# A change to a kernel

A Trainium2 kernel in raw Bass. Each change is traced through the code before it is run; then its result is given, and at the end why.

## The inputs

From the reference program:

~~~python
kernel_name = 'mk_dlrm_tower_d1_rec_r8_4de1dd'
~~~

The reference program's inputs, by name, type and shape:

~~~text
dense_ctx: float32 [1024, 16]
ids: int32 [1024, 39]
tbl_0: float32 [1000, 16]
tbl_1: float32 [125000, 16]
tbl_2: float32 [12500, 16]
tbl_3: float32 [12500, 16]
tbl_4: float32 [125000, 16]
tbl_5: float32 [1250, 16]
tbl_6: float32 [1000, 16]
tbl_7: float32 [12500, 16]
tbl_8: float32 [12500, 16]
tbl_9: float32 [125000, 16]
tbl_10: float32 [125000, 16]
tbl_11: float32 [12500, 16]
tbl_12: float32 [1000, 16]
tbl_13: float32 [1250, 16]
tbl_14: float32 [1000, 16]
tbl_15: float32 [125000, 16]
tbl_16: float32 [125000, 16]
tbl_17: float32 [1250, 16]
tbl_18: float32 [12500, 16]
tbl_19: float32 [12500, 16]
tbl_20: float32 [1250, 16]
tbl_21: float32 [1250, 16]
tbl_22: float32 [1250, 16]
tbl_23: float32 [12500, 16]
tbl_24: float32 [1250, 16]
tbl_25: float32 [125000, 16]
tbl_26: float32 [125000, 16]
tbl_27: float32 [125000, 16]
tbl_28: float32 [12500, 16]
tbl_29: float32 [1250, 16]
tbl_30: float32 [12500, 16]
tbl_31: float32 [125000, 16]
tbl_32: float32 [1000, 16]
tbl_33: float32 [1000, 16]
tbl_34: float32 [1250, 16]
tbl_35: float32 [12500, 16]
tbl_36: float32 [125000, 16]
tbl_37: float32 [125000, 16]
tbl_38: float32 [1000, 16]
W_top1: float32 [272, 512]
b_top1: float32 [512]
W_top2: float32 [512, 256]
b_top2: float32 [256]
W_top3: float32 [256, 1]
L0_rec_W0: float32 [128, 1521]
L0_rec_W1: float32 [128, 4992]
~~~

## The kernel

This version passes the check below. Parts that the changes do not touch are left out, as marked.

~~~python
from contextlib import ExitStack
import concourse.bass as bass
from concourse import mybir
F32 = mybir.dt.float32
BF16 = mybir.dt.bfloat16
I32 = mybir.dt.int32
ALU = mybir.AluOpType
ACT = mybir.ActivationFunctionType
P = 128
FIELDS = 39
WIDTH = 16
BATCH = 1024
TILES = BATCH // P
CHUNKS = 4
CB = P // CHUNKS
COLS = WIDTH * CB
BLOCKS = 4
BB = CB // BLOCKS
PARTS = 3
ITEMS = 4
LEFTS = 3
MEMBERS = [(0, 1), (0, 2), (1, 2), (0, 3), (1, 3), (2, 3)]
GROUPS = len(MEMBERS)
FIRST_GROUP = [m * (m - 1) // 2 for m in range(ITEMS)]
PF = PARTS * FIELDS
J = FIELDS + 1
H = 128
HID1, HID2 = 512, 256
M1, M2 = HID1 // P, HID2 // P
HALF = WIDTH // 2
SMALL = 16
SP = 125
DEPTHS = (8, 10)
BATCHES = ((0, 4), (4, 10), (10, 16))
HOTS = 4
HALF_SMALL = SMALL // 2
C_PICK = 0
C_SPREAD = C_PICK + ITEMS * P
C_IDENT = C_SPREAD + J
C_MASK = C_IDENT + P
C_ROWS = C_MASK + BB
C_LEAVE = C_ROWS + sum(DEPTHS)
C_ALL = C_LEAVE + 2
def build(nc, ids, ids_small, tables, consts, w0a, w0b, w0_squares, w1, dense, wt1, wtd, b1, wt2, b2, wt3, out):
    depth = [t.shape[0] // SP for t in tables[0:SMALL]]
    first_slot = [sum(depth[0:f]) for f in range(SMALL + 1)]
    slots = first_slot[SMALL]
    rows_at = [sum(DEPTHS[0:DEPTHS.index(d)]) for d in depth]
    with ExitStack() as ctx:
        def sb(name, shape, dt=F32):
            return ctx.enter_context(nc.sbuf_tensor(name, shape, dt))
        def pb(name):
            return ctx.enter_context(nc.psum_tensor(name, [P, 512], F32))
        def sem(name):
            return ctx.enter_context(nc.semaphore(name))
# ... lines 56 to 59 left out
        emb = sb("emb", [P, 2, FIELDS, WIDTH])
        rest = sb("rest", [P, FIELDS, WIDTH])
        parts = sb("parts", [P, PARTS, FIELDS, WIDTH], BF16)
        cols = sb("cols", [P, P, WIDTH], BF16)
# ... lines 64 to 77 left out
        gram = sb("gram", [P, J, P])
        z2_sb = sb("z2_sb", [P, P])
        dense_sb = sb("dense_sb", [WIDTH, BATCH])
        wtd_sb = sb("wtd_sb", [WIDTH, HID1])
        dense_part = sb("dense_part", [P, M1, BATCH])
        wt1_sb = sb("wt1_sb", [P, 2, HID1])
        b1_sb = sb("b1_sb", [P, M1])
        wt2_sb = sb("wt2_sb", [P, M1, HID2])
        b2_sb = sb("b2_sb", [P, M2])
        wt3_sb = sb("wt3_sb", [P, M2])
        hid1_sum = sb("hid1_sum", [P, M1, P])
        hid1 = sb("hid1", [P, M1, P])
        hid2 = sb("hid2", [P, M2, P])
# ... lines 91 to 106 left out
        x1_ps = [pb("x1_ps0"), pb("x1_ps1")]
        gram_ps = [pb("gram_ps0"), pb("gram_ps1")]
        spread_ps = pb("spread_ps")
        misc_ps = pb("misc_ps")
# ... lines 111 to 124 left out
        w0_ready = sem("w0_ready")
        dense_done = sem("dense_done")
        dense_copied = sem("dense_copied")
        rows_ready = sem("rows_ready")
        rows_seen = sem("rows_seen")
        gathered = [sem("gathered0"), sem("gathered1")]
        emb_read = sem("emb_read")
        split_step = sem("split_step")
        split_done = sem("split_done")
        turned = sem("turned")
        cols_copied = sem("cols_copied")
        cols_copied_2 = sem("cols_copied_2")
        picked = sem("picked")
        left_copied = sem("left_copied")
        pairs_done = sem("pairs_done")
        squares_step = sem("squares_step")
        squares_rested = sem("squares_rested")
        squares_done = sem("squares_done")
        ws_step = sem("ws_step")
# ... lines 144 to 148 left out
        gram_copied = sem("gram_copied")
        z2_done = sem("z2_done")
        z2_copied = sem("z2_copied")
        hid1_done = sem("hid1_done")
        hid1_added = sem("hid1_added")
        hid1_ready = sem("hid1_ready")
        hid2_done = sem("hid2_done")
        hid2_ready = sem("hid2_ready")
        score_done = sem("score_done")
        score_copied = sem("score_copied")
        stored = sem("stored")
        block = ctx.enter_context(nc.Block())
        def turned_view(bank):
            return bank[0:PF, :].bitcast(BF16).rearrange("p (d b) -> p b d", b=P)
        @block.sync
        def _(sp):
            sp.dma_start(ids_sb[:], ids).then_inc(ids_loaded, 16)
            sp.dma_start(ids_rep, ids_small.to_broadcast([P, SMALL * P])).then_inc(ids_rep_loaded, 16)
            sp.dma_start(consts_sb[:], consts).then_inc(consts_loaded, 16)
            for n, (lo, hi) in enumerate(BATCHES):
                for f in range(lo, hi):
                    sp.dma_start(small_tab[0:SP, first_slot[f]:first_slot[f + 1], :],
                                 tables[f].rearrange("(p m) d -> p m d", p=SP)).then_inc(small_loaded[n], 16)
                if n == 0:
                    for dst, src in ((dense_sb[:], dense), (wtd_sb[:], wtd), (b1_sb[:], b1)):
                        sp.dma_start(dst, src).then_inc(dense_loaded, 16)
            for dst, src in ((w0[:], w0a), (w0_other[:], w0b), (ws[0:PF], w0_squares)):
                sp.dma_start(dst, src).then_inc(w0_loaded, 16)
            sp.dma_start(w1_sb[:], w1).then_inc(w1_loaded, 16)
            for dst, src in ((wt1_sb[:], wt1), (wt2_sb[:], wt2), (b2_sb[:], b2), (wt3_sb[:], wt3)):
                sp.dma_start(dst, src).then_inc(mlp_loaded, 16)
            sp.wait_ge(score_copied, TILES)
            sp.dma_start(out, y_sb[:]).then_inc(stored, 16)
            sp.wait_ge(stored, 16)
        @block.gpsimd
        def _(pool):
            def gather(k, parity, fields=range(FIELDS)):
                nc.gpsimd.tensor_copy(rows_now[:, parity:parity + 1, :], ids_sb[:, bass.ds(k, 1), :]
                                      ).then_inc(rows_ready, 1)
                pool.wait_ge(rows_ready, k + 1)
                pool.sem_inc(rows_seen, 1)
                for f in fields:
                    pool.indirect_dma_start(
                        out=emb[:, parity, f, :], out_offset=None, in_=tables[f],
                        in_offset=bass.IndirectOffsetOnAxis(ap=rows_now[:, parity, f:f + 1], axis=0),
                    ).then_inc(gathered[parity], 16)
            pool.wait_ge(ids_loaded, 16)
            gather(0, 0, range(SMALL, FIELDS))
            gather(1, 1)
            with pool.Fori(1, TILES // 2) as pair:
                k = 2 * pair
                pool.wait_ge(emb_read, k - 1)
                gather(k, 0)
                pool.wait_ge(emb_read, k)
                gather(k + 1, 1)
        @block.scalar
        def _(act):
            def small_batch_part(n, a):
                lo, hi = (first_slot[f] for f in BATCHES[n])
                if a == 0:
                    act.wait_ge(small_loaded[n], 16 * (BATCHES[n][1] - BATCHES[n][0]))
                else:
                    act.wait_ge(small_rested, 2 * n + 1)
                src = (small_tab, small_rest)[a]
                nc.scalar.copy(small_parts[0:SP, lo:hi, a, :], src[0:SP, lo:hi, :]).then_inc(small_step, 1)
            def copy_small(bank):
                act.wait_ge(hot_used, HALF_SMALL * (bank + 1))
                f = HALF_SMALL * bank
                nc.scalar.copy(parts[:, :, f:f + HALF_SMALL, :],
                               gram_ps[bank][:, 0:HALF_SMALL * PARTS * WIDTH].rearrange(
                                   "p (f a d) -> p a f d", a=PARTS, d=WIDTH)).then_inc(small_copied, 1)
            def copy_dense(steps):
                act.wait_ge(dense_loaded, 48)
                for n in steps:
                    m, half = n // 2, n % 2
                    act.wait_ge(dense_done, n + 1)
                    nc.scalar.activation(dense_part[:, m, half * 512:half * 512 + 512], x1_ps[n % 2][:],
                                         ACT.Identity, bias=b1_sb[:, m:m + 1]).then_inc(dense_copied, 1)
            def copy_cols(k):
                act.wait_ge(turned, 2 * k + 1)
                nc.scalar.copy(cols[0:PF, :, 0:HALF], turned_view(spread_ps)).then_inc(cols_copied, 1)
            def copy_left(c, which, first=False):
                for a in which:
                    act.wait_ge(picked, ITEMS * c + a + 1)
                    if a == 0 and not first:
                        act.wait_ge(pairs_done, ITEMS * c)
                    nc.scalar.copy(left[:, a, :], pick_ps[a % 2][:]).then_inc(left_copied, 1)
            def squares_copy(c, a):
                if a == 0:
                    act.wait_ge(pairs_done, ITEMS * c + 1)
                else:
                    act.wait_ge(squares_rested, c + 1)
                nc.scalar.copy(squares_part[0:PF, a, :], (squares, squares_rest)[a][0:PF]).then_inc(squares_step, 1)
            def copy_x1(c, first=False):
                act.wait_ge(x1_done, c + 1)
                if not first:
                    act.wait_ge(gram_done, BLOCKS * c)
                return c
            def copy_x1_of(bank, c, first=False):
                copy_x1(c, first)
                nc.scalar.copy(x1_sb[:], x1_ps[bank][:].rearrange("p (q i) -> p q i", i=H)
                               ).then_inc(x1_copied, 1)
            def copy_gram(k, s, q):
                act.wait_ge(gram_done, BLOCKS * (CHUNKS * k + s) + q + 1)
                b = s * CB + q * BB
                nc.scalar.copy(gram[:, :, b:b + BB],
                               gram_ps[q % 2][:, 0:J * BB].rearrange("p (j b) -> p j b", b=BB)
                               ).then_inc(gram_copied, 1)
            def copy_z2(k):
                act.wait_ge(z2_done, k + 1)
                nc.scalar.copy(z2_sb[:], misc_ps[:, 0:P]).then_inc(z2_copied, 1)
            def relu_hid1(k, first=False):
                act.wait_ge(hid1_added, k + 1)
                if not first:
                    act.wait_ge(hid2_done, k)
                nc.scalar.activation(hid1[:], hid1_sum[:], ACT.Relu).then_inc(hid1_ready, 1)
            def relu_hid2(k, first=False):
                act.wait_ge(hid2_done, k + 1)
                if not first:
                    act.wait_ge(score_done, k)
                for m in range(M2):
                    nc.scalar.activation(hid2[:, m, :], misc_ps[:, m * P:(m + 1) * P], ACT.Relu,
                                         bias=b2_sb[:, m:m + 1]).then_inc(hid2_ready, 1)
            def copy_score(k):
                act.wait_ge(score_done, k + 1)
                nc.scalar.copy(y_sb[:, bass.ds(k * P, P)], misc_ps[0:1, 0:P]).then_inc(score_copied, 1)
            def tile(k, first=False, second=False, last=False):
                for s in range(CHUNKS):
                    c = CHUNKS * k + s
                    grams = not (first and s == 0)
                    gk, gs = (k - 1, CHUNKS - 1) if s == 0 else (k, s - 1)
                    if grams:
                        copy_x1_of(gs % 2, c - 1, first=first and s == 1)
                    if s == 1 and not first:
                        act.wait_ge(hid1_done, k)
                    if s == 2 and not first:
                        relu_hid1(k - 1, first=second)
                    if s < 3:
                        copy_left(c + 1, (0, 1))
                        squares_copy(c + 1, 0)
                        for q in range(BLOCKS):
                            if q == 2:
                                squares_copy(c + 1, 1)
                                copy_left(c + 1, (2,))
                            if grams:
                                copy_gram(gk, gs, q)
                            if s == 2 and q == 2 and not first:
                                relu_hid2(k - 1, first=second)
                        if s == 0 and not first:
                            copy_z2(k - 1)
                    elif last:
                        for q in range(BLOCKS):
                            copy_gram(gk, gs, q)
                    else:
                        copy_cols(k + 1)
                        copy_gram(gk, gs, 0)
                        copy_left(c + 1, (0, 1))
                        squares_copy(c + 1, 0)
                        for q in range(1, BLOCKS):
                            copy_gram(gk, gs, q)
                        squares_copy(c + 1, 1)
                        copy_left(c + 1, (2,))
                    if s == 3 and not first:
                        copy_score(k - 1)
            act.wait_ge(ids_rep_loaded, 16)
            nc.scalar.copy(ids_f16, ids_rep.rearrange("p (f b) -> p f b", b=P)).then_inc(small_step, 1)
            act.wait_ge(consts_loaded, 16)
            nc.scalar.copy(row_numbers, consts_sb[:, C_ROWS:C_LEAVE, None].to_broadcast([P, sum(DEPTHS), P])
                           ).then_inc(small_step, 1)
# ... lines 318 to 325 left out
            small_batch_part(2, 1)
            copy_dense(range(5, 7))
            copy_small(0)
            copy_small(1)
            copy_dense(range(7, 8))
            act.wait_ge(constants_ready, 3)
            copy_cols(0)
            copy_left(0, (0, 1), first=True)
            squares_copy(0, 0)
            squares_copy(0, 1)
            copy_left(0, (2,), first=True)
            act.wait_ge(mlp_loaded, 64)
            tile(0, first=True)
            tile(1, second=True)
            with act.Fori(2, TILES - 1) as k:
                tile(k)
            tile(TILES - 1, last=True)
            end = TILES - 1
            copy_x1_of((CHUNKS - 1) % 2, CHUNKS * TILES - 1)
            for q in range(BLOCKS):
                copy_gram(end, CHUNKS - 1, q)
            copy_z2(end)
            relu_hid1(end)
            relu_hid2(end)
            copy_score(end)
        @block.vector
        def _(dve):
            def split(k, parity, first=False):
                at = SMALL if first else 0
                e, rest_e = emb[:, parity, at:, :], rest[:, at:, :]
                part = [parts[:, a, at:, :] for a in range(PARTS)]
                dve.wait_ge(gathered[parity], 8 * FIELDS * (k + 2 - parity) - (16 * SMALL if parity == 0 else 0))
                if not first:
                    dve.wait_ge(turned, 2 * k)
                nc.vector.tensor_copy(part[0], e).then_inc(split_step, 1)
                dve.wait_ge(split_step, 2 * k + 1)
                nc.vector.tensor_tensor(rest_e, e, part[0], ALU.subtract).then_inc(emb_read, 1)
            def split_rest(k, first=False):
                at = SMALL if first else 0
                rest_e, part = rest[:, at:, :], [parts[:, a, at:, :] for a in range(PARTS)]
                dve.wait_ge(emb_read, k + 1)
                nc.vector.tensor_copy(part[1], rest_e).then_inc(split_step, 1)
                dve.wait_ge(split_step, 2 * k + 2)
                nc.vector.tensor_tensor(part[2], rest_e, part[1], ALU.subtract).then_inc(split_done, 1)
            def small_rests(n, step):
                lo, hi = (first_slot[f] for f in BATCHES[n])
                rest_n, tab_n = small_rest[0:SP, lo:hi, :], small_tab[0:SP, lo:hi, :]
                part = [small_parts[0:SP, lo:hi, a, :] for a in range(PARTS)]
                dve.wait_ge(small_step, 2 + 2 * n + step + 1)
                if step == 0:
                    dve.wait_ge(small_loaded[n], 16 * (BATCHES[n][1] - BATCHES[n][0]))
                    nc.vector.tensor_tensor(rest_n, tab_n, part[0], ALU.subtract).then_inc(small_rested, 1)
                else:
                    nc.vector.tensor_tensor(part[2], rest_n, part[1], ALU.subtract).then_inc(small_rested, 1)
            def one_hot(f):
                if f >= HOTS:
                    dve.wait_ge(hot_used, f - HOTS + 1)
                nc.vector.tensor_tensor(hot[0:SP, f % HOTS, 0:depth[f], :],
                                        ids_f16[0:SP, f:f + 1, :].to_broadcast([SP, depth[f], P]),
                                        row_numbers[0:SP, rows_at[f]:rows_at[f] + depth[f], :],
                                        ALU.is_equal).then_inc(hot_done, 1)
            def copy_cols(k):
                dve.wait_ge(turned, 2 * k + 2)
                nc.vector.tensor_copy(cols[0:PF, :, HALF:WIDTH], turned_view(misc_ps)).then_inc(cols_copied_2, 1)
            def multiply(c, buf, m):
                dve.wait_ge(picked, ITEMS * c + m + 1)
                dve.wait_ge(left_copied, LEFTS * c + min(m + 1, LEFTS))
                if m == 0:
                    nc.vector.tensor_tensor(squares[:], pick_ps[0][:], left[:, 0, :], ALU.mult).then_inc(pairs_done, 1)
                else:
                    at = FIRST_GROUP[m]
                    nc.vector.tensor_tensor(pairs[:, buf, at:at + m, :],
                                            pick_ps[m % 2][:, None, :].to_broadcast([P, m, COLS]),
                                            left[:, 0:m, :], ALU.mult).then_inc(pairs_done, 1)
            def squares_leave(c, first=False):
                dve.wait_ge(squares_step, 2 * c + 1)
                if not first:
                    dve.wait_ge(squares_done, c)
                nc.vector.scalar_tensor_tensor(squares_rest[0:PF], squares_part[0:PF, 0, :],
                                               consts_sb[0:PF, C_LEAVE:C_LEAVE + 1], squares[0:PF],
                                               ALU.mult, ALU.add).then_inc(squares_rested, 1)
            def squares_place(c, buf):
                dve.wait_ge(squares_step, 2 * c + 2)
                nc.vector.scalar_tensor_tensor(square_parts[0:PF, buf, :], squares_part[0:PF, 1, :],
                                               consts_sb[0:PF, C_LEAVE + 1:C_LEAVE + 2], squares_rest[0:PF],
                                               ALU.mult, ALU.add).then_inc(squares_done, 1)
            def split_ws():
                nc.vector.tensor_copy(ws_parts[0:PF, 0, :], ws[0:PF]).then_inc(ws_step, 1)
                dve.wait_ge(ws_step, 1)
                nc.vector.tensor_tensor(ws_rest[0:PF], ws[0:PF], ws_parts[0:PF, 0, :], ALU.subtract).then_inc(ws_step, 1)
                dve.wait_ge(ws_step, 2)
                nc.vector.tensor_copy(ws_parts[0:PF, 1, :], ws_rest[0:PF]).then_inc(ws_step, 1)
                dve.wait_ge(ws_step, 3)
                nc.vector.tensor_tensor(ws_parts[0:PF, 2, :], ws_rest[0:PF], ws_parts[0:PF, 1, :], ALU.subtract
                                        ).then_inc(ws_step, 1)
            def diagonal(c, buf, first=False):
                dve.wait_ge(spread_done, c + 1)
                if not first:
                    dve.wait_ge(gram_done, BLOCKS * (c - 1))
                e = spread_ps[:, 0:BLOCKS * J].rearrange("p (q j) -> p q j", j=J)
                nc.vector.tensor_tensor(
                    spread_e[:, buf], e[:, :, :, None].to_broadcast([P, BLOCKS, J, BB]),
                    consts_sb[:, None, None, C_MASK:C_ROWS].to_broadcast([P, BLOCKS, J, BB]),
                    ALU.mult).then_inc(diag_done, 1)
            def add_hid1(k):
                dve.wait_ge(hid1_done, k + 1)
                nc.vector.tensor_tensor(hid1_sum[:], misc_ps[:].rearrange("p (m b) -> p m b", b=P),
                                        dense_part[:, :, bass.ds(k * P, P)], ALU.add).then_inc(hid1_added, 1)
            def finish(c, buf, first=False):
                squares_place(c, buf)
                diagonal(c, buf, first=first)
            def chunk_0(k, early=False):
                c = CHUNKS * k
                if not early:
                    dve.wait_ge(x1_done, c - 1)
                for m in range(ITEMS):
                    multiply(c, 0, m)
                    if m == 1:
                        squares_leave(c, first=early)
            def tile(k, parity, first=False, second=False, last=False):
                for s in range(CHUNKS - 1):
                    c, buf = CHUNKS * k + s + 1, (s + 1) % 2
                    if s == 1 and not first:
                        add_hid1(k - 1)
                    if not (first and s == 0):
                        dve.wait_ge(x1_done, c - 1)
                    multiply(c, buf, 0)
                    multiply(c, buf, 1)
                    if s == 0:
                        finish(c - 1, 1 - buf, first=first)
                    squares_leave(c)
                    if s == (2 if second else 1) and not first and not last:
                        split(k + 1, 1 - parity)
                    if s == 2 and not first and not last:
                        split_rest(k + 1)
                    multiply(c, buf, 2)
                    if s == 2 and first:
                        split(k + 1, 1 - parity)
                        split_rest(k + 1)
                        diagonal(c, buf)
                        multiply(c, buf, 3)
                        squares_place(c, buf)
                    else:
                        multiply(c, buf, 3)
                        finish(c, buf, first=first and s == 0)
                if not last:
                    copy_cols(k + 1)
                    chunk_0(k + 1)
            nc.vector.memset(cols[96:P], 1.0).then_inc(constants_ready, 2)
            dve.wait_ge(consts_loaded, 16)
            nc.vector.tensor_copy(consts_bf[:], consts_sb[:, 0:C_MASK]).then_inc(constants_ready, 1)
            for n, (lo, hi) in enumerate(BATCHES):
                small_rests(n, 0)
                for f in range(lo, lo + 2):
                    one_hot(f)
                small_rests(n, 1)
                for f in range(lo + 2, hi):
                    one_hot(f)
            split(0, 0, first=True)
            split_rest(0, first=True)
            dve.wait_ge(w0_loaded, 48)
            nc.vector.tensor_tensor(w0[:], w0[:], w0_other[:], ALU.add).then_inc(w0_ready, 1)
            split_ws()
            dve.wait_ge(small_copied, 2)
            copy_cols(0)
            chunk_0(0, early=True)
            tile(0, 0, first=True)
            dve.wait_ge(dense_copied, 2 * M1)
            tile(1, 1, second=True)
            with dve.Fori(1, TILES // 2 - 1) as pair:
                k = 2 * pair
                tile(k, 0)
                tile(k + 1, 1)
            tile(TILES - 2, 0)
            tile(TILES - 1, 1, last=True)
            add_hid1(TILES - 1)
        @block.tensor
        def _(pe):
            def small_field(f):
                batch = next(n for n, (lo, hi) in enumerate(BATCHES) if lo <= f < hi)
                if f == BATCHES[batch][0]:
                    pe.wait_ge(small_rested, 2 * batch + 2)
                pe.wait_ge(hot_done, f + 1)
                at = f % HALF_SMALL * PARTS * WIDTH
                for m in range(depth[f]):
                    mm = nc.tensor.matmul(gram_ps[f // HALF_SMALL][:, at:at + PARTS * WIDTH],
                                          hot[0:SP, f % HOTS, m, :],
                                          small_parts[0:SP, first_slot[f] + m, :, :].rearrange("p a d -> p (a d)"),
                                          start=(m == 0), stop=(m == depth[f] - 1))
                mm.then_inc(hot_used, 1)
            def dense_products(steps):
                pe.wait_ge(dense_loaded, 48)
                for n in steps:
                    m, half = n // 2, n % 2
                    if n >= 2:
                        pe.wait_ge(dense_copied, n - 1)
                    nc.tensor.matmul(x1_ps[n % 2][:], wtd_sb[:, m * P:(m + 1) * P],
                                     dense_sb[:, half * 512:half * 512 + 512],
                                     start=True, stop=True).then_inc(dense_done, 1)
            def turn(k, half, first=False, used=None):
                if half == 0:
                    pe.wait_ge(split_done, k + 1)
                    if not first:
                        pe.wait_ge(diag_done, CHUNKS * k)
                elif used is not None:
                    pe.wait_ge(hid2_ready, M2 * used)
                out_ps = (spread_ps, misc_ps)[half][0:PF, :].bitcast(BF16)
                for n in range(HALF):
                    mm = nc.tensor.transpose(out_ps[:, n * P:(n + 1) * P],
                                             parts[:, :, :, half * HALF + n].rearrange("p a f -> p (a f)"),
                                             consts_bf[:, C_IDENT:C_IDENT + P])
                mm.then_inc(turned, 1)
            def spread(s, c, first=False):
                if not first:
                    pe.wait_ge(diag_done, c)
                for q in range(BLOCKS):
                    b = s * CB + q * BB
                    mm = nc.tensor.matmul(spread_ps[:, q * J:(q + 1) * J], cols[0:PF + 1, b:b + BB, :].rearrange("p b d -> p (b d)"),
                                          consts_bf[0:PF + 1, C_SPREAD:C_SPREAD + J], start=True, stop=True)
                mm.then_inc(spread_done, 1)
            def pick(k, s, c, m, first=False):
                if m == 0 and s == 0:
                    pe.wait_ge(cols_copied, k + 1)
                    pe.wait_ge(cols_copied_2, k + 1)
                if m < 2 and not first:
                    pe.wait_ge(pairs_done, ITEMS * c + m - 1)
                elif m >= 2:
                    pe.wait_ge(pairs_done, ITEMS * c + m - 1)
                at = C_PICK + m * P
                nc.tensor.matmul(pick_ps[m % 2][:], consts_bf[0:PF, at:at + P],
                                 cols[0:PF, s * CB:(s + 1) * CB, :], start=True, stop=True).then_inc(picked, 1)
            def sum_pairs(c, buf, g, early=False):
                if g in FIRST_GROUP[1:]:
                    pe.wait_ge(pairs_done, ITEMS * c + FIRST_GROUP.index(g, 1) + 1)
                if g == 0 and not early:
                    pe.wait_ge(x1_copied, c - 1)
                for q in range(BLOCKS):
                    mm = nc.tensor.matmul(x1_ps[buf][:, q * H:(q + 1) * H],
                                          pairs[:, buf, g, q * P:(q + 1) * P], w0[:, g, :],
                                          start=(g == 0 and q == 0), stop=False,
                                          skip_group_check=True)
            def sum_squares(c, buf):
                pe.wait_ge(squares_done, c + 1)
                for q in range(BLOCKS):
                    for a in range(PARTS):
                        mm = nc.tensor.matmul(x1_ps[buf][:, q * H:(q + 1) * H],
                                              square_parts[0:PF, buf, q * P:(q + 1) * P], ws_parts[0:PF, a, :],
                                              start=False, stop=(a == PARTS - 1), skip_group_check=True)
                mm.then_inc(x1_done, 1)
            def gram_block(c, buf, q, early=False):
                if q == 0:
                    pe.wait_ge(x1_copied, c + 1)
                    pe.wait_ge(diag_done, c + 1)
                if not (early and q < 2):
                    pe.wait_ge(gram_copied, BLOCKS * c + q - 1)
                nc.tensor.matmul(gram_ps[q % 2][:, 0:J * BB], x1_sb[:, q, :],
                                 spread_e[:, buf, q].rearrange("p j b -> p (j b)"),
                                 start=True, stop=True).then_inc(gram_done, 1)
            def second_layer(k, first=False):
                if not first:
                    pe.wait_ge(score_copied, k)
                pe.wait_ge(gram_copied, CHUNKS * BLOCKS * (k + 1))
                for j in range(FIELDS):
                    mm = nc.tensor.matmul(misc_ps[:, 0:P], w1_sb[:, j, :], gram[:, j, :],
                                          start=(j == 0), stop=(j == FIELDS - 1))
                mm.then_inc(z2_done, 1)
            def mlp1(k):
                pe.wait_ge(z2_copied, k + 1)
                for m in range(M1):
                    at = misc_ps[:, m * P:(m + 1) * P]
                    nc.tensor.matmul(at, wt1_sb[:, 0, m * P:(m + 1) * P], gram[:, FIELDS, :], start=True, stop=False)
                    mm = nc.tensor.matmul(at, wt1_sb[:, 1, m * P:(m + 1) * P], z2_sb[:], start=False, stop=True)
                mm.then_inc(hid1_done, 1)
            def mlp2(k):
                pe.wait_ge(hid1_ready, k + 1)
                for m in range(M2):
                    for n in range(M1):
                        mm = nc.tensor.matmul(misc_ps[:, m * P:(m + 1) * P], wt2_sb[:, n, m * P:(m + 1) * P],
                                              hid1[:, n, :], start=(n == 0), stop=(n == M1 - 1))
                mm.then_inc(hid2_done, 1)
            def mlp3(k):
                pe.wait_ge(hid2_ready, M2 * (k + 1))
                for n in range(M2):
                    mm = nc.tensor.matmul(misc_ps[0:1, 0:P], wt3_sb[:, n:n + 1], hid2[:, n, :],
                                          start=(n == 0), stop=(n == M2 - 1))
                mm.then_inc(score_done, 1)
            early_picks = {0: (0,), 1: (1,), 2: (2,), 3: (3,)}
            late_picks = {2: (0, 1), 3: (2,), 4: (3,)}
            picks = [early_picks] * (CHUNKS - 1) + [late_picks]
            def tile(k, first=False, second=False, last=False):
                for s in range(CHUNKS):
                    c = CHUNKS * k + s
                    buf, nbuf = s % 2, (s + 1) % 2
                    nk, ns = (k + 1, 0) if s == CHUNKS - 1 else (k, s + 1)
                    grams = not (first and s == 0)
                    prepare = not (last and s == CHUNKS - 1)
                    for g in range(GROUPS):
                        sum_pairs(c, buf, g, early=first and s < 2)
                        if s == CHUNKS - 1 and prepare and g < 2:
                            turn(nk, g, used=None if first else k)
                        if grams and 1 <= g <= BLOCKS:
                            gram_block(c - 1, nbuf, g - 1, early=first and s == 1)
                        if prepare and g in picks[s]:
                            for m in picks[s][g]:
                                pick(nk, ns, c + 1, m)
                        if prepare and g == 3:
                            spread(ns, c + 1)
                        if not first:
                            if s == 1 and g == 0:
                                mlp1(k - 1)
                            if s == 2 and g == 2:
                                mlp2(k - 1)
                            if s == 3 and g == 4:
                                mlp3(k - 1)
                    if first and s == 0:
                        pe.wait_ge(ws_step, 4)
                    sum_squares(c, buf)
                    if not first and s == 0:
                        second_layer(k - 1, first=second)
# ... lines 645 to 655 left out
            pe.wait_ge(constants_ready, 3)
            pe.wait_ge(dense_copied, 2 * M1)
            turn(0, 0, first=True)
            turn(0, 1)
            for m in range(ITEMS):
                pick(0, 0, 0, m, first=True)
            spread(0, 0, first=True)
            pe.wait_ge(w0_ready, 1)
            tile(0, first=True)
            pe.wait_ge(w1_loaded, 16)
            pe.wait_ge(mlp_loaded, 64)
            tile(1, second=True)
            with pe.Fori(2, TILES - 1) as k:
                tile(k)
            tile(TILES - 1, last=True)
            end = TILES - 1
            for q in range(BLOCKS):
                gram_block(CHUNKS * TILES - 1, (CHUNKS - 1) % 2, q)
            second_layer(end)
            mlp1(end)
            mlp2(end)
            mlp3(end)
def quads():
    n = FIELDS - 3
    u = (n, n + 1, n + 2)
    first = [[] for _ in range(FIELDS)]
    others = []
    for t in range(n):
        first[t].append((t, (t + 2) % n, (t + 10) % n, (t + 17) % n))
        first[t].append((t, (t + 3) % n, (t + 14) % n, (t + 23) % n))
        if t < 9:
            first[u[t % 3]].append((u[t % 3], t, (t + 1) % n, (t + 5) % n))
        else:
            first[t].append((t, u[t % 3], (t + 1) % n, (t + 5) % n))
    for t in range(6):
        first[t].append((t, t + 6, t + 12, t + 18))
        (first[t + 6] if t < 3 else others).append((t + 6, t, t + 24, t + 30))
        others.append((t + 12, t + 18, t + 24, t + 30))
    others.append((u[0], u[1], u[2], 0))
    others.append(others[0])
    sets = [first[f][part] for part in range(PARTS) for f in range(FIELDS)] + others
    assert len(sets) == P
    return sets
# ... lines 699 to 701 left out
    for part in range(PARTS):
        for row, fields in enumerate(quads()):
# ... lines 704 to 713 left out
    at = C_ROWS
# ... lines 715 to 723 left out
    used = np.zeros(left.shape, bool)
# ... lines 725 to 732 left out
def kernel(**inputs):
# ... lines 734 to 738 left out
    lf, rt, used = pair_fields()
# ... lines 740 to 743 left out
    arrays = {
# ... lines 745 to 750 left out
        "w0_squares": np.tile(w.diagonal(axis1=1, axis2=2).T, (PARTS, 1)),
# ... lines 752 to 762 left out
    for name, a in arrays.items():
        arrays[name] = np.ascontiguousarray(a)
        aps[name] = nc.dram_tensor(f"{name}_dram", a.shape, mybir.dt.from_np(a.dtype), kind="ExternalInput").ap()
    out = nc.dram_tensor("y_dram", (1, BATCH), F32, kind="ExternalOutput").ap()
# ... lines 767 to 771 left out
~~~

## The check

Each version is built for the chip and then run in the instruction-level simulator with its race detector on. The run must end, and the outputs must be finite and agree with the reference within bounds. A version can fail by a data race, a semaphore race, a deadlock, NaN or inf, wrong values, a read of memory that it has not written, or a refusal by the build. The simulator fills memory that was never written with NaN and refuses most reads of bytes that still belong to an earlier tile.

## Change 1, to the kernel above

~~~diff
--- before.py
+++ after.py
@@ -33,6 +33,7 @@
 DEPTHS = (8, 10)
 BATCHES = ((0, 4), (4, 10), (10, 16))
 HOTS = 4
+EARLY = 32
 HALF_SMALL = SMALL // 2
 C_PICK = 0
 C_SPREAD = C_PICK + ITEMS * P
@@ -128,12 +129,15 @@
         rows_ready = sem("rows_ready")
         rows_seen = sem("rows_seen")
         gathered = [sem("gathered0"), sem("gathered1")]
+        gathered_early = sem("gathered_early")
+        early_step = sem("early_step")
         emb_read = sem("emb_read")
         split_step = sem("split_step")
         split_done = sem("split_done")
         turned = sem("turned")
         cols_copied = sem("cols_copied")
         cols_copied_2 = sem("cols_copied_2")
+        first_cols_copied = sem("first_cols_copied")
         picked = sem("picked")
         left_copied = sem("left_copied")
         pairs_done = sem("pairs_done")
@@ -152,6 +156,7 @@
         hid1_done = sem("hid1_done")
         hid1_added = sem("hid1_added")
         hid1_ready = sem("hid1_ready")
+        last_hid1_ready = sem("last_hid1_ready")
         hid2_done = sem("hid2_done")
         hid2_ready = sem("hid2_ready")
         score_done = sem("score_done")
@@ -182,7 +187,7 @@
             sp.wait_ge(stored, 16)
         @block.gpsimd
         def _(pool):
-            def gather(k, parity, fields=range(FIELDS)):
+            def gather(k, parity, fields=range(FIELDS), early=0):
                 nc.gpsimd.tensor_copy(rows_now[:, parity:parity + 1, :], ids_sb[:, bass.ds(k, 1), :]
                                       ).then_inc(rows_ready, 1)
                 pool.wait_ge(rows_ready, k + 1)
@@ -191,10 +196,10 @@
                     pool.indirect_dma_start(
                         out=emb[:, parity, f, :], out_offset=None, in_=tables[f],
                         in_offset=bass.IndirectOffsetOnAxis(ap=rows_now[:, parity, f:f + 1], axis=0),
-                    ).then_inc(gathered[parity], 16)
+                    ).then_inc(gathered_early if f < early else gathered[parity], 16)
             pool.wait_ge(ids_loaded, 16)
             gather(0, 0, range(SMALL, FIELDS))
-            gather(1, 1)
+            gather(1, 1, early=EARLY)
             with pool.Fori(1, TILES // 2) as pair:
                 k = 2 * pair
                 pool.wait_ge(emb_read, k - 1)
@@ -224,9 +229,9 @@
                     act.wait_ge(dense_done, n + 1)
                     nc.scalar.activation(dense_part[:, m, half * 512:half * 512 + 512], x1_ps[n % 2][:],
                                          ACT.Identity, bias=b1_sb[:, m:m + 1]).then_inc(dense_copied, 1)
-            def copy_cols(k):
+            def copy_cols(k, rows=slice(0, P), done=cols_copied):
                 act.wait_ge(turned, 2 * k + 1)
-                nc.scalar.copy(cols[0:PF, :, 0:HALF], turned_view(spread_ps)).then_inc(cols_copied, 1)
+                nc.scalar.copy(cols[0:PF, rows, 0:HALF], turned_view(spread_ps)[:, rows, :]).then_inc(done, 1)
             def copy_left(c, which, first=False):
                 for a in which:
                     act.wait_ge(picked, ITEMS * c + a + 1)
@@ -268,6 +273,16 @@
                     act.wait_ge(score_done, k)
                 for m in range(M2):
                     nc.scalar.activation(hid2[:, m, :], misc_ps[:, m * P:(m + 1) * P], ACT.Relu,
+                                         bias=b2_sb[:, m:m + 1]).then_inc(hid2_ready, 1)
+            def relu_last():
+                for m in range(M1):
+                    if m % 2 == 0:
+                        act.wait_ge(hid1_done, TILES - 1 + m // 2 + 1)
+                    nc.scalar.activation(hid1[:, m, :], x1_ps[m // 2][:, m % 2 * P:(m % 2 + 1) * P], ACT.Relu,
+                                         bias=b1_sb[:, m:m + 1]).then_inc(last_hid1_ready, 1)
+                for m in range(M2):
+                    act.wait_ge(hid2_done, TILES - 1 + m + 1)
+                    nc.scalar.activation(hid2[:, m, :], gram_ps[m][:, 0:P], ACT.Relu,
                                          bias=b2_sb[:, m:m + 1]).then_inc(hid2_ready, 1)
             def copy_score(k):
                 act.wait_ge(score_done, k + 1)
@@ -329,9 +344,10 @@
             copy_small(1)
             copy_dense(range(7, 8))
             act.wait_ge(constants_ready, 3)
-            copy_cols(0)
+            copy_cols(0, slice(0, CB), first_cols_copied)
             copy_left(0, (0, 1), first=True)
             squares_copy(0, 0)
+            copy_cols(0, slice(CB, P))
             squares_copy(0, 1)
             copy_left(0, (2,), first=True)
             act.wait_ge(mlp_loaded, 64)
@@ -345,28 +361,35 @@
             for q in range(BLOCKS):
                 copy_gram(end, CHUNKS - 1, q)
             copy_z2(end)
-            relu_hid1(end)
-            relu_hid2(end)
+            relu_last()
             copy_score(end)
         @block.vector
         def _(dve):
-            def split(k, parity, first=False):
-                at = SMALL if first else 0
-                e, rest_e = emb[:, parity, at:, :], rest[:, at:, :]
-                part = [parts[:, a, at:, :] for a in range(PARTS)]
-                dve.wait_ge(gathered[parity], 8 * FIELDS * (k + 2 - parity) - (16 * SMALL if parity == 0 else 0))
-                if not first:
+            def split(k, parity, at=0):
+                e, rest_e, part = emb[:, parity, at:, :], rest[:, at:, :], parts[:, 0, at:, :]
+                dve.wait_ge(gathered[parity], 8 * FIELDS * (k + 2 - parity) - 16 * (SMALL, EARLY)[parity])
+                if at != SMALL:
                     dve.wait_ge(turned, 2 * k)
-                nc.vector.tensor_copy(part[0], e).then_inc(split_step, 1)
+                nc.vector.tensor_copy(part, e).then_inc(split_step, 1)
                 dve.wait_ge(split_step, 2 * k + 1)
-                nc.vector.tensor_tensor(rest_e, e, part[0], ALU.subtract).then_inc(emb_read, 1)
-            def split_rest(k, first=False):
-                at = SMALL if first else 0
+                nc.vector.tensor_tensor(rest_e, e, part, ALU.subtract).then_inc(emb_read, 1)
+            def split_rest(k, at=0):
                 rest_e, part = rest[:, at:, :], [parts[:, a, at:, :] for a in range(PARTS)]
                 dve.wait_ge(emb_read, k + 1)
                 nc.vector.tensor_copy(part[1], rest_e).then_inc(split_step, 1)
                 dve.wait_ge(split_step, 2 * k + 2)
                 nc.vector.tensor_tensor(part[2], rest_e, part[1], ALU.subtract).then_inc(split_done, 1)
+            def split_early():
+                e, rest_e, part = emb[:, 1, 0:EARLY, :], rest[:, 0:EARLY, :], [parts[:, a, 0:EARLY, :] for a in range(PARTS)]
+                dve.wait_ge(gathered_early, 16 * EARLY)
+                dve.wait_ge(turned, 2)
+                nc.vector.tensor_copy(part[0], e).then_inc(early_step, 1)
+                dve.wait_ge(early_step, 1)
+                nc.vector.tensor_tensor(rest_e, e, part[0], ALU.subtract).then_inc(early_step, 1)
+                dve.wait_ge(early_step, 2)
+                nc.vector.tensor_copy(part[1], rest_e).then_inc(early_step, 1)
+                dve.wait_ge(early_step, 3)
+                nc.vector.tensor_tensor(part[2], rest_e, part[1], ALU.subtract).then_inc(early_step, 1)
             def small_rests(n, step):
                 lo, hi = (first_slot[f] for f in BATCHES[n])
                 rest_n, tab_n = small_rest[0:SP, lo:hi, :], small_tab[0:SP, lo:hi, :]
@@ -384,9 +407,9 @@
                                         ids_f16[0:SP, f:f + 1, :].to_broadcast([SP, depth[f], P]),
                                         row_numbers[0:SP, rows_at[f]:rows_at[f] + depth[f], :],
                                         ALU.is_equal).then_inc(hot_done, 1)
-            def copy_cols(k):
+            def copy_cols(k, rows=slice(0, P), done=cols_copied_2):
                 dve.wait_ge(turned, 2 * k + 2)
-                nc.vector.tensor_copy(cols[0:PF, :, HALF:WIDTH], turned_view(misc_ps)).then_inc(cols_copied_2, 1)
+                nc.vector.tensor_copy(cols[0:PF, rows, HALF:WIDTH], turned_view(misc_ps)[:, rows, :]).then_inc(done, 1)
             def multiply(c, buf, m):
                 dve.wait_ge(picked, ITEMS * c + m + 1)
                 dve.wait_ge(left_copied, LEFTS * c + min(m + 1, LEFTS))
@@ -454,20 +477,18 @@
                     if s == 0:
                         finish(c - 1, 1 - buf, first=first)
                     squares_leave(c)
+                    if s == 2 and first:
+                        split_early()
                     if s == (2 if second else 1) and not first and not last:
                         split(k + 1, 1 - parity)
                     if s == 2 and not first and not last:
                         split_rest(k + 1)
                     multiply(c, buf, 2)
-                    if s == 2 and first:
-                        split(k + 1, 1 - parity)
-                        split_rest(k + 1)
-                        diagonal(c, buf)
-                        multiply(c, buf, 3)
-                        squares_place(c, buf)
-                    else:
-                        multiply(c, buf, 3)
-                        finish(c, buf, first=first and s == 0)
+                    multiply(c, buf, 3)
+                    finish(c, buf, first=first and s == 0)
+                if first:
+                    split(1, 1, at=EARLY)
+                    split_rest(1, at=EARLY)
                 if not last:
                     copy_cols(k + 1)
                     chunk_0(k + 1)
@@ -481,13 +502,14 @@
                 small_rests(n, 1)
                 for f in range(lo + 2, hi):
                     one_hot(f)
-            split(0, 0, first=True)
-            split_rest(0, first=True)
+            split(0, 0, at=SMALL)
+            split_rest(0, at=SMALL)
             dve.wait_ge(w0_loaded, 48)
             nc.vector.tensor_tensor(w0[:], w0[:], w0_other[:], ALU.add).then_inc(w0_ready, 1)
             split_ws()
             dve.wait_ge(small_copied, 2)
-            copy_cols(0)
+            copy_cols(0, slice(0, CB), first_cols_copied)
+            copy_cols(0, slice(CB, P))
             chunk_0(0, early=True)
             tile(0, 0, first=True)
             dve.wait_ge(dense_copied, 2 * M1)
@@ -498,7 +520,6 @@
                 tile(k + 1, 1)
             tile(TILES - 2, 0)
             tile(TILES - 1, 1, last=True)
-            add_hid1(TILES - 1)
         @block.tensor
         def _(pe):
             def small_field(f):
@@ -522,9 +543,11 @@
                     nc.tensor.matmul(x1_ps[n % 2][:], wtd_sb[:, m * P:(m + 1) * P],
                                      dense_sb[:, half * 512:half * 512 + 512],
                                      start=True, stop=True).then_inc(dense_done, 1)
-            def turn(k, half, first=False, used=None):
+            def turn(k, half, first=False, used=None, early=False):
                 if half == 0:
                     pe.wait_ge(split_done, k + 1)
+                    if early:
+                        pe.wait_ge(early_step, 4)
                     if not first:
                         pe.wait_ge(diag_done, CHUNKS * k)
                 elif used is not None:
@@ -543,8 +566,10 @@
                     mm = nc.tensor.matmul(spread_ps[:, q * J:(q + 1) * J], cols[0:PF + 1, b:b + BB, :].rearrange("p b d -> p (b d)"),
                                           consts_bf[0:PF + 1, C_SPREAD:C_SPREAD + J], start=True, stop=True)
                 mm.then_inc(spread_done, 1)
-            def pick(k, s, c, m, first=False):
-                if m == 0 and s == 0:
+            def pick(k, s, c, m, first=False, after_first=False):
+                if m == 0 and first:
+                    pe.wait_ge(first_cols_copied, 2)
+                elif m == 0 and (s == 0 or after_first):
                     pe.wait_ge(cols_copied, k + 1)
                     pe.wait_ge(cols_copied_2, k + 1)
                 if m < 2 and not first:
@@ -603,6 +628,29 @@
                         mm = nc.tensor.matmul(misc_ps[:, m * P:(m + 1) * P], wt2_sb[:, n, m * P:(m + 1) * P],
                                               hid1[:, n, :], start=(n == 0), stop=(n == M1 - 1))
                 mm.then_inc(hid2_done, 1)
+            def last_mlp():
+                end = TILES - 1
+                at = [x1_ps[m // 2][:, m % 2 * P:(m % 2 + 1) * P] for m in range(M1)]
+                cut = [slice(m * P, (m + 1) * P) for m in range(M1)]
+                for m in range(M1):
+                    nc.tensor.matmul(at[m], wtd_sb[:, cut[m]], dense_sb[:, end * P:], start=(m % 2 == 0), stop=False,
+                                     skip_group_check=True)
+                for m in range(M1):
+                    nc.tensor.matmul(at[m], wt1_sb[:, 0, cut[m]], gram[:, FIELDS, :], start=False, stop=False,
+                                     skip_group_check=True)
+                pe.wait_ge(z2_copied, end + 1)
+                for m in range(M1):
+                    mm = nc.tensor.matmul(at[m], wt1_sb[:, 1, cut[m]], z2_sb[:], start=False, stop=True,
+                                          skip_group_check=True)
+                    if m % 2 == 1:
+                        mm.then_inc(hid1_done, 1)
+                for m in range(M2):
+                    for n in range(M1):
+                        if m == 0:
+                            pe.wait_ge(last_hid1_ready, n + 1)
+                        mm = nc.tensor.matmul(gram_ps[m][:, 0:P], wt2_sb[:, n, cut[m]], hid1[:, n, :],
+                                              start=(n == 0), stop=(n == M1 - 1))
+                    mm.then_inc(hid2_done, 1)
             def mlp3(k):
                 pe.wait_ge(hid2_ready, M2 * (k + 1))
                 for n in range(M2):
@@ -622,13 +670,13 @@
                     for g in range(GROUPS):
                         sum_pairs(c, buf, g, early=first and s < 2)
                         if s == CHUNKS - 1 and prepare and g < 2:
-                            turn(nk, g, used=None if first else k)
+                            turn(nk, g, used=None if first else k, early=first)
                         if grams and 1 <= g <= BLOCKS:
                             gram_block(c - 1, nbuf, g - 1, early=first and s == 1)
                         if prepare and g in picks[s]:
                             for m in picks[s][g]:
-                                pick(nk, ns, c + 1, m)
-                        if prepare and g == 3:
+                                pick(nk, ns, c + 1, m, after_first=first and s == 0)
+                        if prepare and g == (4 if s == 0 else 3):
                             spread(ns, c + 1)
                         if not first:
                             if s == 1 and g == 0:
@@ -672,8 +720,7 @@
             for q in range(BLOCKS):
                 gram_block(CHUNKS * TILES - 1, (CHUNKS - 1) % 2, q)
             second_layer(end)
-            mlp1(end)
-            mlp2(end)
+            last_mlp()
             mlp3(end)
 def quads():
     n = FIELDS - 3
~~~

### Trace

1. The hunks in order.
- Constant `EARLY = 32`; new semaphores `gathered_early`, `early_step`, `first_cols_copied`, `last_hid1_ready`.
- Pool: `gather(1, 1, early=EARLY)` sends the counts of fields 0..31 to `gathered_early`.
- Scalar: `copy_cols` takes rows and a semaphore. `relu_last` reads `x1_ps` and `gram_ps`. The prologue copies rows 0:32 of `cols`, then rows 32:128 after `squares_copy(0, 0)`.
- Vector: `split`/`split_rest` take `at`; `split_early` is new. In tile 0 the split of tile 1 moves, and the special order at s == 2 goes. `copy_cols(0)` becomes two copies. The last `add_hid1` goes.
- Tensor: `turn` may wait on `early_step`. `pick` waits on `first_cols_copied` when first, with the full waits moved to chunk 1. `spread` is issued at g == 4 when s == 0. `last_mlp` replaces `mlp1`/`mlp2` at the end.

2. Gather counts. For gather(1), 32 increments of 16 go to `gathered_early`, total 512, matching `16 * EARLY`. The remaining 7 fields give 112 on `gathered[1]`. The wait for k = 1 is 8*39*2 - 512 = 112. For k = 3 it is 1248 - 512 = 736 = 112 + 624. For k = 7 it is 2496 - 512 = 1984 = 112 + 3*624. Parity 0 at k = 0 gives 624 - 256 = 368 = 23*16. All of these are full totals, so no partial completion can satisfy a wait.

3. `split_early` and reuse. It waits `turned` 2, so both transposes of `parts` for tile 0 have ended. Each dependent pair is guarded by `early_step` 1, 2, 3. PE waits `early_step` 4 in `turn(1, 0)`. Can gather(3) overwrite `emb[:, 1, 0:32]` too early? It waits `emb_read` 3 - 1 = 2, raised by `split(1, 1, at=EARLY)`, and the vector queue had already passed `early_step` 2 and 3 before issuing that. `split_step` reaches 3 after its first copy, as its wait asks, and 4 after `split_rest`. Closed.

4. Does the moved split deadlock tile 0? PE stops at s = 3, g = 0 in `turn(1, 0)` on `split_done` 2. Vector must first finish its s = 2 body for chunk 3. That needs `picked` 16 and `spread_done` 4, both issued by PE in s = 2. It also needs `gram_done` 4*(3-1) = 8, which PE's s = 2 gram blocks of chunk 1 supply, and `squares_step` 8 from scalar's s = 2. None of these needs PE's s = 3, so the queues advance.

5. The tail. `mlp1(0..6)` leaves `hid1_done` at 7; `last_mlp` makes 8 and 9, and `relu_last` waits 8 and 9. `hid2_done` is likewise 7, then 8 and 9. `hid2_ready` ends at 16, as `mlp3(7)` asks. `last_hid1_ready` counts 1..4 for n + 1.
Banks: `x1_ps[1]` was last read by the copy of chunk 31, and `gram_block(31, ...)` waits `x1_copied` 32. `gram_ps` is free after `gram_copied` 128 in `second_layer`. In `x1_ps[0]`, m = 0 starts and m = 1 does not. The Trainium skill's PSUM page says `first_mm` clears the written bits of the whole bank, so m = 1 overwrites and later matmuls add. The bias `b1_sb` replaces the one formerly inside `dense_part`. `misc_ps` is free for `mlp3` after `z2_copied` 8. Old readers of `hid1` and `hid2` are covered, because scalar already waited `hid2_done` 7 and `score_done` 7 in tile 7. The tail holds.

6. The split of `copy_cols(0)` on the read side. Scalar and vector each add 1 to `first_cols_copied`; PE waits 2, the whole total, so the wait is unambiguous. The four first picks read `cols[0:PF, 0:32, :]`, exactly the rows copied. Chunk 1's pick m = 0 has `after_first`, so it waits `cols_copied` 1 and `cols_copied_2` 1 before reading rows 32:64. `spread(0, 0)` also reads only rows 0:32, plus the memset row. Reads of `cols` are ordered.

7. The same split on the source side: who may overwrite the transposed data before the second copy reads it? `turn(0, 0)` puts half 0 in `spread_ps`: `(spread_ps, misc_ps)[half][0:PF, :].bitcast(BF16)`, blocks of 128 bf16 columns for n = 0..7. Scalar's second copy, `copy_cols(0, slice(CB, P))`, reads columns n*128 + 32..127 of that bank.
The next PE writer of `spread_ps` is `spread(0, 0, first=True)`, issued straight after the four picks. It writes fp32 columns 0..159 on 128 partitions, i.e. bf16 columns 0..319, covering all of n = 0 and n = 1 and half of n = 2. It is the same bank, with overlapping bytes.

8. Is that write ordered after scalar's second read? `spread` with `first` skips `pe.wait_ge(diag_done, c)`. The waits PE has passed by then, after the turns, are:
- `first_cols_copied` 2, which covers only rows 0:32;
- `pairs_done` 0 + 2 - 1 = 1 at pick m = 2;
- `pairs_done` 2 at pick m = 3.
`pairs_done` 2 comes from vector's `multiply(0, 0, 1)`, which waits `picked` 2 and `left_copied` 2. Scalar raises `left_copied` 2 in `copy_left(0, (0, 1), first=True)`. After that scalar issues `squares_copy(0, 0)`, and only then the copy of rows 32:128. The vector's `multiply` 1 does not wait on `squares_step`; `squares_leave` does, but it comes after `multiply` 1 in `chunk_0`. So no chain leads from `cols_copied` to `spread(0, 0)`. Before the change, pick m = 0 waited `cols_copied` 1, and that wait protected the bank. It now sits in chunk 1's pick, after the spread.

9. Could another wait hide it? `pe.wait_ge(constants_ready, 3)` and `dense_copied` 8 precede the turns. `w0_ready` comes after the spread. The left-out PE lines stand before the turns and cannot wait on a copy that itself needs `turned`. The order is therefore missing in the printed code.
In time, after `left_copied` 2, scalar runs a 512-element copy and then a 768-element copy. Vector meanwhile does one 512-element multiply, then PE does one pick and the spread. By the Trainium skill's rate of 0.833 ns per element plus a fixed part, scalar's second copy is likely still running when the spread writes. That is also a write and a read by two engines on one bank and quadrant, which the PSUM page calls a collision.

10. The other half: `misc_ps` is read by both vector copies, which precede `chunk_0` on that queue. The next PE writer of `misc_ps` is `turn(1, 1)`, far later, after `split_done` 2. Vector produced that count after waiting on later results, and PE also waited `cols_copied_2` 1 at chunk 1's pick. No fault there. Scalar's second copy also writes `cols[0:PF, 32:128, 0:8]`, disjoint from what PE reads before `cols_copied`.

11. Weighing. Counts, the moved split, and the tail hold. The one fault is PE's `spread(0, 0, first=True)` writing `spread_ps` with nothing ordering it after scalar's `copy_cols(0, slice(CB, P))`. It lies in the prologue, before any output is formed, and the missing order exists on every schedule. Overwritten values might also give wrong results, but a race detector would meet the unordered pair first. The forecast is a data race on the `spread_ps` bank.

Verdict before the run: it fails with a data race (chance of passing: 4 in 100).

### Result

The version produced NaN or inf.

~~~text
NonfiniteError: spread_ps has 20 nan elements, 0.022257834757834757%
~~~

## Trying a fix

Steps 7 and 8 found this fault. The message counts the bf16 view that scalar's `copy_cols(0, slice(CB, P))` reads: 20 of 117 * 96 * 8 = 89856 elements is 0.02226 %. They are NaN because halves of fp32 words from `spread(0, 0, first=True)` are read as bf16.

~~~diff
--- before.py
+++ after.py
@@ -708,4 +708,5 @@
             for m in range(ITEMS):
                 pick(0, 0, 0, m, first=True)
+            pe.wait_ge(cols_copied, 1)
             spread(0, 0, first=True)
             pe.wait_ge(w0_ready, 1)
~~~

`cols_copied` reaches 1 only when scalar's second copy has ended, so the spread can no longer overwrite its source. No deadlock arises: that copy needs `turned` 1, `picked` 2 and `pairs_done` 1, none of which needs the spread. The first picks still start after `first_cols_copied` 2. No count changes. The rest risk is a second fault in the moved split or the new tail, whose printed counts and bank reuse hold on a recount. Chance of passing: 92 in 100.

The patched version passed the check.

The run confirms that `pe.wait_ge(cols_copied, 1)` is enough for the check; the patched version was not run on a chip. The patch cures the fault: the overwrite now follows the last read of `spread_ps`. It gives up the overlap of `spread(0, 0, first=True)` with scalar's second copy, while the first picks keep their early start. The same wait could stand inside `spread` under `first`.

## Why change 1 failed

The deciding rule is this: a write that reuses `spread_ps` must be ordered after the last read of its old bytes. In the old kernel pick m = 0 gave that order. It waited for `cols_copied` 1, which then stood for the whole of scalar's copy, and the spread came later on the same queue.

A chip could read overwritten data too: nothing orders the overwrite after the read. If the two overlap in time, the Trainium skill's PSUM page also calls it a bank collision.

The trace in hindsight. Steps 7 and 8 reached the real pair, and their counts hold: 160 fp32 columns, and `pairs_done` 1 and 2. Step 11 went wrong: "a race detector would meet the unordered pair first" was assumed, with no rule behind it. The result shows a finiteness failure instead.

Step 7 had the material for this. It set fp32 writes over a region that `turned_view(spread_ps)` reads through `.bitcast(BF16)`. The low half of an fp32 sum can hold any bits, and one with all exponent bits set reads as NaN or inf. Step 11 considered only a race or wrong values.

Step 9 called the scalar copy likely still running when the spread writes. The message shows that at least part of the write was visible to the read. It does not show whether the two overlapped, so the collision remains unproved in this run. The step also gave no total time for either side.

Steps 2 to 5, on the counts, the moved split and the tail, agree with the printed code, and the patched version passes with all of them in place.

To carry over. When one copy out of a PSUM bank is split in two, check that the next writer of that bank is ordered after the second part as well as the first. If the reader views the bank through a narrower bitcast, count NaN among the ways an overwrite can show.
